# A change to a kernel

A Trainium2 kernel in raw Bass. Each change is traced through the code before it is run; then its result is given, and at the end why.

## The inputs

The reference program's inputs, by name, type and shape:

~~~text
x: float32 [8, 256, 256]
cond_1024: float32 [8, 256]
L0_cond_Wx: float32 [256, 1024]
L0_cond_Wh: float32 [256, 1024]
L0_cond_b: float32 [1024]
L1_cond_Wx: float32 [256, 256]
L1_cond_Wh: float32 [256, 256]
L1_cond_b: float32 [256]
L2_cond_gate_w: float32 [768, 4]
L2_cond_gate_b: float32 [4]
L2_cond_time_w: float32 [256, 8]
L2_cond_time_b: float32 [8]
L2_cond_ew1: float32 [4, 256, 1024]
L2_cond_eb1: float32 [4, 1024]
L2_cond_ew2: float32 [4, 1024, 256]
L2_cond_eb2: float32 [4, 256]
L2_cond_sw1: float32 [256, 1024]
L2_cond_sb1: float32 [1024]
L2_cond_sw2: float32 [1024, 256]
L2_cond_sb2: float32 [256]
L3_cond_Wx: float32 [256, 1024]
L3_cond_Wh: float32 [256, 1024]
L3_cond_b: float32 [1024]
~~~

## The kernel

This version passes the check below. Parts that the changes do not touch are left out, as marked.

~~~python
from contextlib import ExitStack
import concourse.bass as bass
from concourse import mybir
F32 = mybir.dt.float32
F16 = mybir.dt.float16
I32 = mybir.dt.int32
ALU = mybir.AluOpType
ACT = mybir.ActivationFunctionType
AX_X = mybir.AxisListType.X
P = 128
HALVES = 2
GATES = 4
PARTS = 2
GATE_COLUMN = (3, 1, 0, 2)
CANDIDATE = 3
BLOCK = 32
RNN_BATCH = 2
# ... lines 18 to 26 stand in the diff
ROOM_TRAIL = 3
MIDDLE_ROOMS = (8, 8, 7)
EIGHT = 8
# ... lines 30 to 32 left out
W_LEAST = 2.0 ** -40
def cond_residual_kernel(nc, x, cond_1024, L0_Wx, L0_Wh, L0_b, L1_Wx, L1_Wh, L1_b, gate_w, gate_b, time_w, time_b,
                         ew1, eb1, ew2, eb2, sw1, sb1, sw2, sb2, L3_Wx, L3_Wh, L3_b, out):
    B, T, D = x.shape
    E, _, H = ew1.shape
    assert D == HALVES * P and B == 8 and T % BLOCK == 0 and L0_Wh.shape == (D, GATES * D)
    BLOCKS = T // BLOCK
    TOK = BLOCK * B
    COLS = HALVES * B
# ... lines 42 to 46 left out
    FILLS = HALVES * GATES // 2
    RNN_FILL = FILLS
    EARLY_FILLS = FILLS + 1
    EARLY_BANKS = 3
# ... lines 51 to 54 left out
    LAID = 8
    def x_products_3_at(slot):
        fill, r = divmod(slot - PRODUCTS_SLOT_3, 2)
        return (fill, (2 * r, 2 * r + 1)) if 0 <= fill < FILLS else None
    MASKED = {1: SPANS[1], 2: SPANS[0]}
    def served(c, e):
        first, last = c * BLOCK, (c + 1) * BLOCK
        if e in MASKED:
            a, b_ = MASKED[e]
            if a <= first < b_:
                first = min(b_, last)
# ... lines 66 to 77 left out
    SECOND = DRAIN + len(MIDDLE_ROOMS) - 1
    UNITS = SECOND + T
# ... lines 80 to 83 left out
    def other_products(u):
        if u < DRAIN:
            return 2 * (u % LAID == RNN_LAG) + (u % LAID == RNN_LAG + 4) + (first_h3_at(u) is not None)
        slot = (u - SECOND) % BLOCK
        if 1 <= u - SECOND <= FILLS:
            return 6
        return 4 * (x_products_3_at(slot) is not None) + 2 * (slot == 1)
    def room(u):
        if DRAIN <= u <= SECOND:
            return MIDDLE_ROOMS[u - DRAIN]
# ... lines 94 to 100 stand in the diff
    xT_in = [[] for _ in range(UNITS)]
    unit = 0
    def place(need, what):
        nonlocal unit
        while left[unit] < need:
            unit += 1
        left[unit] -= need
# ... lines 108 to 114 stand in the diff
            unit = max(unit, free_from[-EARLY_BANKS])
        early_order.append((n, fill))
        if fill is None:
            xT_unit[n] = place(3, ("x", n, None, 0))
            at = xT_unit[n] + 1 + bool(act_fills[xT_unit[n] + 1])
            for k in range(HALVES):
                xT_in[at].append((n, k))
            free_from.append(at + 1)
            return
# ... lines 124 to 134 stand in the diff
                place_early(n + 1, None)
            place_early(n, fill)
# ... lines 137 to 145 stand in the diff
    for q in range(GROUPS + LAG):
        if q < GROUPS:
            items.append(("up", q))
# ... lines 149 to 151 left out
    products_in = [[] for _ in range(UNITS)]
    unit = 0
    for n in range(MMS):
# ... lines 155 to 159 left out
        while len(products_in[unit]) >= room(unit):
# ... lines 161 to 173 left out
        last = end["down", GPE * (n + 1) - 1]
        ok = n + 1 == len(RUNS) or last + 1 < begin["down", GPE * (n + 1)]
        evac_in[last + 1 if ok else last].append(n)
    evac_unit = {n: u for u, ns in enumerate(evac_in) for n in ns}
    assert all(evac_unit[FIRST_RUN[c + 1] - 1 - (e < E)] <= SECOND + BLOCK * (c - 1) + slot
               for c in range(1, BLOCKS) for e, slot in ((0, LOAD_SLOT - 1), (E, LOAD_SHARED_SLOT)))
    OCTETS = T // LAID
    act_load = [2 * len(gelu_in[u]) + 2 * len(evac_in[u]) + len(act_fills[u]) + len(xT_in[u]) + 2 * (2 <= u - SECOND < 2 + FILLS)
                + 1.6 * (0 <= u - L3_STEP - 16 < GATES) for u in range(UNITS)]
    lays_in = [[] for _ in range(UNITS)]
    for o in range(2 * OCTETS):
        first = 0 if o < OCTETS else SECOND
        i = o % OCTETS
        if i == 0:
# ... lines 188 to 193 stand in the diff
                window = [u for u in window if (u - SECOND) % BLOCK > PRODUCTS_SLOT_3 + 4 * (m + 1) + 1]
            u = min(window, key=lambda u: (act_load[u] + (1 if (u - first) % BLOCK == 2 and o > OCTETS else 0), u))
            act_load[u] += 1.6
            lays_in[u].append((o, m))
    EARLY_ROWS = (("L0_b", GATES * HALVES), ("cond", B * HALVES), ("L1_b", HALVES))
    LATE_ROWS = (("L3_b", GATES * HALVES), ("eb1", E * TILES), ("sb1", TILES), ("eb2", E * HALVES), ("sb2", HALVES))
    ROWS = {}
    at = 0
    for name, rows_ in EARLY_ROWS + LATE_ROWS:
        ROWS[name] = at
        at += rows_
    NROWS = at
    NEARLY = ROWS["L3_b"]
    VEC_AT = 2 * TOK - P
    with ExitStack() as ctx:
# ... lines 209 to 214 left out
        wx = sb("wx", [P, HALVES, GATES * D])
# ... lines 216 to 233 left out
        zeros = sb("zeros", [P, P], F16)
# ... lines 235 to 246 left out
        xz = sb("xz", [P, 2, HALVES, BLOCK, GATES, B])
# ... lines 248 to 259 left out
        x1 = sb("x1", [P, T, HALVES, B])
# ... lines 261 to 269 left out
        before = sb("before", [B, E, E])
# ... lines 271 to 288 left out
        up_ps = psum("up")
        down_ps = psum("down")
        bulk0 = psum("bulk0")
# ... lines 292 to 296 left out
        def early_bank(n, fill):
            return early_banks[EARLY_NO[n, fill] % EARLY_BANKS]
# ... lines 299 to 303 left out
        consts = sem("consts")
# ... lines 305 to 316 left out
        xT_ps, xT_ready, xz_ps, xz_ready = sem("xT_ps"), sem("xT_ready"), sem("xz_ps"), sem("xz_ready")
        fill_ps, act_fill, dve_fill, xz_loaded = sem("fill_ps"), sem("act_fill"), sem("dve_fill"), sem("xz_loaded")
# ... lines 319 to 345 left out
        Z_COLS = GATES * PARTS * B
        assert LAID * Z_COLS == 512 and BLOCK % LAID == 0
        def z_of(step, m):
            first = step % LAID * Z_COLS
# ... lines 350 to 362 left out
        def rnn_z_of(slot):
            first = slot % LAID * COLS * PARTS
            return z1[:, first:first + COLS * PARTS].rearrange("p (m a b) -> p m a b", a=PARTS, b=B)
        SUM_PIECES = [[] for _ in range(T // HALF_BLOCK)]
        for n, (a, b_) in enumerate(SPANS):
# ... lines 368 to 374 left out
        def combine(dve, n, i):
            flat = "p t h b -> p (t h) b"
            done = combined_before(n) + i
            e = ACTIVE[n][i // 2]
            a, b_ = served(n, e)
# ... lines 380 to 384 left out
            if i > 0:
                dve.wait_ge(x2_op, done)
# ... lines 387 to 392 left out
            else:
                nc.vector.tensor_tensor(acc, base, part[:, a:b_].rearrange(flat), ALU.add).then_inc(x2_op, 1)
        @block.sync
        def _(sp):
# ... lines 397 to 406 left out
            sp.dma_start(wx[:], L0_Wx.rearrange("(k p) n -> p k n", p=P)).then_inc(wx_in, 16)
# ... lines 408 to 427 left out
            def store_fills(s):
                for n, fill, j in act_fills[s]:
# ... lines 430 to 433 left out
                    sp.wait_ge(act_fill, act_filled(n, fill))
                    sp.dma_start(xz_dram[n, :, of_half].rearrange("p f c -> p (f c)"),
                                 y[:, of_half].rearrange("p e t h b -> p (e t h b)")).then_inc(fill_stored[i], 16)
            def load_xz(n):
                for i in range(STORES):
                    sp.wait_ge(fill_stored[i], 16 * (n - 1))
                sp.wait_ge(lay_ready, HALVES * (BLOCK // LAID) * (n - 1))
                sp.wait_ge(rnn_z_ready, BLOCK * (n - 1))
                sp.dma_start(xz[:, n % 2].rearrange("p m t g b -> p (m t g b)"),
                             xz_dram[n, :, 0:FILLS].rearrange("p f c -> p (f c)")).then_inc(xz_loaded, 16)
                sp.dma_start(rnn_xz[:, n % 2].rearrange("p t h b -> p (t h b)"),
                             xz_dram[n, :, RNN_FILL]).then_inc(xz_loaded, 16)
            for s in range(T):
# ... lines 447 to 454 left out
                if s == L3_STEP - 1:
                    sp.dma_start(wx[:], L3_Wh.rearrange("(k p) n -> p k n", p=P)).then_inc(wh3_in, 16)
                store_experts(s)
                if s == T - 4:
                    sp.wait_ge(wh3_split, 1)
                    sp.wait_ge(h0_z, 1)
                    sp.dma_start(wx[:], L3_Wx.rearrange("(k p) n -> p k n", p=P)).then_inc(wx_in, 16)
# ... lines 462 to 503 left out
        def _(pe):
            def mm(out_ap, lhsT, rhs, start, stop):
                return nc.tensor.matmul(out_ap, lhsT, rhs, start=start, stop=stop, skip_group_check=True)
            def tb(ap):
                return ap.rearrange("p (t b) -> p t b", b=B)
            def gate_column(gate, m):
                return GATE_COLUMN[gate] * D + m * P
            def transposes(n, bank):
                pe.wait_ge(x_in, 16 * XTILES * (n + 1))
                for k in range(HALVES):
                    for j in range(XTILES):
# ... lines 515 to 525 stand in the diff
            def lstm_step(step, w16):
                for k in range(HALVES):
                    pe.wait_ge(h_ready, HALVES * (step - 1) + k + 1)
                    for m in range(HALVES):
                        if k == 0 and step % T in (1,) + tuple(range(LAID, T, LAID)):
                            pe.wait_ge(lay_ready, HALVES * (step // LAID) + m + 1)
                        zp = z_of(step, m).rearrange("p g a b -> p g (a b)")
                        for gate in range(GATES):
                            c = gate_column(gate, m)
                            for a in range(PARTS):
                                last = mm(zp[:, gate], w16[:, a, k, c:c + P], h16[:, (step - 1) % LAID, k].rearrange("p a b -> p (a b)"),
# ... lines 537 to 539 left out
            def first_h3(n):
                c = gate_column(n % GATES, n // GATES)
                for k in range(HALVES):
                    last = mm(bulk0[:, n * B:(n + 1) * B], wx[:, k, c:c + P], cond_T()[:, k], k == 0, k == 1)
                if n == GATES * HALVES - 1:
                    last.then_inc(h0_z, 1)
            def first_h_product(fill):
                for j in range(2):
# ... lines 548 to 554 stand in the diff
            def max_spread(n):
                pe.wait_ge(w_all_ready, n + 1)
                mm(top_banks[n][:, P:P + 1], ones[0:1, :], w_all[0:1, n:n + 1], True, True).then_inc(w_top_ready, 1)
            def rnn_x_product(bank, r, rhs, first_block):
                m, k = r // HALVES, r % HALVES
                last = mm(tb(bank[:, m * TOK:(m + 1) * TOK]), w1[:, 0, k, m * P:(m + 1) * P], rhs[:, :, k, :],
                          k == 0, k == HALVES - 1 and not first_block)
                if first_block and k == HALVES - 1:
                    for j in range(HALVES):
                        last = mm(bank[:, m * TOK:m * TOK + B], w1[:, 1, j, m * P:(m + 1) * P], cond_T()[:, j],
                                  False, j == HALVES - 1)
                if r == 2 * HALVES - 1:
                    last.then_inc(fill_ps, 1)
            def rnn_x_parts(slot, parity, t, c):
# ... lines 569 to 572 left out
                if slot % LAID == 0:
                    if slot == 0 and c == 0:
                        pe.wait_ge(act_fill, act_filled(0, RNN_FILL))
                    elif slot == 0 and c == 1:
                        pe.wait_ge(act_fill, act_filled(1, RNN_FILL))
# ... lines 578 to 582 left out
                first = slot % LAID
                zb = z1[:].rearrange("p (n m c) -> p n m c", m=HALVES, c=PARTS * B)[:, first:first + RNN_BATCH]
                for k in range(HALVES):
                    of_batch = h16[:, first:first + RNN_BATCH, k].rearrange("p t a b -> p t (a b)")
                    for m in range(HALVES):
                        for a in range(PARTS):
                            last = mm(zb[:, :, m], w1_16[:, a, 0, k, m * P:(m + 1) * P], of_batch, False, False)
                return last
            def rnn_step(slot, parity, t, c):
# ... lines 592 to 594 left out
                if t > 0:
                    pe.wait_ge(rnn_h_ready, t)
                    for k in range(HALVES):
                        for m in range(HALVES):
                            for a in range(PARTS):
                                last = mm(z[:, m].rearrange("p a b -> p (a b)"),
                                          w1_16[:, a, 1, k, m * P:(m + 1) * P],
                                          rnn_h16[:, k].rearrange("p a b -> p (a b)"), False, k == a == 1)
                last.then_inc(rnn_z_ready, 1)
            def expert_products(u):
                here = products_in[u]
                for n in here:
                    kind, q = items[n // MM_PER_ITEM]
                    r, half = divmod(n % MM_PER_ITEM, 2)
                    whole = n - half in here and n - half + 1 in here
                    if whole and half == 1:
                        continue
                    at, size = half * P, TOK if whole else P
                    first, last_part = r == 0 and half == 0, r == MM_PER_ITEM // 2 - 1 and (whole or half == 1)
                    run, g = divmod(q, GPE)
                    c, e = RUNS[run]
                    if kind == "up":
                        if first:
                            if g == 0 and e == ACTIVE[c][0]:
                                pe.wait_ge(x1_ready, 2 * (c + 1))
                            if g == 0 and stores_before(e, c) == 0:
                                pe.wait_ge(expert_dma[e], 32)
                            if q >= 1:
                                pe.wait_ge(hid_ready, q)
                        j, k = divmod(r, HALVES)
                        t = c * BLOCK + half * HALF_BLOCK
                        last = mm(tb(up_ps[:, j * TOK + at:j * TOK + at + size]),
                                  up_w[:, e, k, (GROUP * g + j) * P:(GROUP * g + j + 1) * P],
                                  x1[:, t:t + size // B, k, :], k == 0 and half == 0, k == 1)
                        if last_part:
                            last.then_inc(up_done, 1)
                    else:
                        if first:
                            pe.wait_ge(hid_ready, q + 1)
                            if g == 0 and run > 0:
                                pe.wait_ge(y_evac, HALVES * run)
                        m, j = divmod(r, GROUP)
                        last = mm(down_ps[:, m * TOK + at:m * TOK + at + size],
                                  down_w[:, e, GROUP * g + j, m * P:(m + 1) * P],
                                  hid[:, q % 4, j * TOK + at:j * TOK + at + size], g == 0 and first,
                                  g == GPE - 1 and j == GROUP - 1)
                        if last_part and g == GPE - 1:
                            last.then_inc(down_done, 1)
# ... lines 643 to 648 stand in the diff
            pe.wait_ge(ident_ready, 4)
            vec_bank = down_ps[:, VEC_AT:VEC_AT + NROWS]
# ... lines 651 to 663 left out
            transposes(0, up_ps)
# ... lines 665 to 667 left out
            late = NROWS - NEARLY
            nc.tensor.transpose(vec_bank[:, NEARLY:NROWS], late_rows[0:late, :], ident[0:late, 0:late]).then_inc(vec_ps, 1)
            pe.wait_ge(wx_in, 16)
# ... lines 671 to 677 stand in the diff
                if fill == 2:
                    transposes(1, up_ps)
            max_spread(1)
            pe.wait_ge(w1_in, 32)
            for r in range(2 * HALVES):
                rnn_x_product(bulk0, r, x1[:, 0:BLOCK], True)
            pe.wait_ge(wh_split, 1)
            def early_products(u):
                for kind, n, fill, r in early_in[u]:
                    item = EARLY_NO[n, fill]
                    if r == 0 and item >= EARLY_BANKS:
                        n_b, fill_b = early_order[item - EARLY_BANKS]
# ... lines 690 to 700 stand in the diff
                    tokens = x1[:, n * BLOCK:(n + 1) * BLOCK]
                    if r == 0 and fill == 0:
                        pe.wait_ge(xT_ready, HALVES * (n + 1))
# ... lines 704 to 710 stand in the diff
                    pe.wait_ge(expert_dma[0], 32)
                    pe.wait_ge(act_fill, act_filled(*LAST_BULK))
                if EARLY_END - 1 <= u <= EARLY_END + 2:
                    for i in range((ROOM_FIRST - len(products_in[u]) - 2 * len(early_in[u])) // 2):
                        mm(bulk0[:, 0:TOK], ones[:], up_w[:, 0, 0, 0:TOK], True, True)
                if LAST_UNIT < u < UNITS - 1:
                    for i in range(3):
                        mm(up_ps[:, 0:TOK], ones[:], up_w[:, 0, 0, 0:TOK], True, True)
            LAST_UNIT = max(evac_unit.values())
            def mod_products():
                pe.wait_ge(gate_params_in, 64)
                pe.wait_ge(silu_ready, 1)
                for n in range(HALVES):
                    mm(bulk0[0:B, 0:2 * E], silu[:, n * B:(n + 1) * B], time_w_sb[:, n, :], n == 0, False)
                mm(bulk0[0:B, 0:2 * E], ones[0:1, 0:B], time_b_sb[0:1, :], False, True).then_inc(mod_ps, 1)
            logits = bulk0[0:B, 0:E]
            def logits_of_sums():
# ... lines 728 to 730 left out
                mm(logits, ones[0:1, 0:B], gate_b_sb[0:1, :], True, False)
                for n in range(3):
                    for k in range(HALVES):
                        mm(logits, sums[:, n, k * B:(k + 1) * B], span_w[:, n, k], False, False)
                for n, w in enumerate((2, 3, 2)):
# ... lines 736 to 745 stand in the diff
                if 0 < s < T:
                    lstm_step(s, wh16)
# ... lines 748 to 786 left out
            for fill in range(FILLS):
                m, f = divmod(fill, 2)
                first = (m * GATES + 2 * f) * B
# ... lines 790 to 804 left out
            for fill in range(FILLS):
                x_products_0(start_banks[fill], fill, 0, EIGHT).then_inc(mid_ps, 1)
# ... lines 807 to 821 left out
            for s in range(T):
# ... lines 823 to 829 left out
                if slot == 0 and n > 0:
                    pe.wait_ge(xz_ready, FILLS * (XB + n + 1))
                if slot == 1 and n > 0:
                    out_transposes(n - 1)
                if 1 <= s <= FILLS:
# ... lines 835 to 838 left out
                    x_products_0(bulk[(s - 1) % 2], s - 1, EIGHT, BLOCK).then_inc(rest_ps, 1)
                if not last_block:
                    if slot == PRODUCTS_SLOT_3:
                        pe.wait_ge(rest_act, FILLS)
# ... lines 843 to 845 left out
                    if x_products_3_at(slot) is not None:
                        fill, rs = x_products_3_at(slot)
                        if fill >= 2 and rs[0] == 0:
                            pe.wait_ge(xz_ready, FILLS * (XB + n + 1) + fill - 1)
# ... lines 850 to 856 left out
        def _(act):
# ... lines 858 to 862 left out
            def first_gates():
                for m in range(HALVES):
                    last = nc.scalar.activation(cell[:, m, 1:1 + GATES].rearrange("p g b -> p (g b)"),
                                                xz[:, 0, m, 0].rearrange("p g b -> p (g b)"),
# ... lines 867 to 873 left out
            def lay(o, m):
                lstm, i = divmod(o, OCTETS)
                n, at = divmod(LAID * i, BLOCK)
                if i > 1:
                    act.wait_ge(zs_ready, HALVES * z_before(LAID * (o - 1)))
                if at == 0 and lstm == 0:
                    if n == 1:
# ... lines 881 to 886 stand in the diff
                    act.wait_ge(xz_ready, FILLS * (n - 1) + 2 * (m + 1))
                source = xz[:, n % 2, m, at:at + LAID].rearrange("p t g b -> p (t g) b")
                nc.scalar.activation(z_banks[o % 2][m][:].rearrange("p (c a b) -> p c a b", a=PARTS, b=B),
                                     source[:, :, None, :].to_broadcast([P, LAID * GATES, PARTS, B]), ACT.Identity,
                                     scale=lay_scale[:, 2 * lstm:2 * lstm + 1]).then_inc(lay_ready, 1)
            def split_high_3(gate):
# ... lines 893 to 895 left out
                nc.scalar.activation(wh16_3[:, 0, :, cols], wx[:, :, cols], ACT.Identity, scale=factor[:, 2:3]
# ... lines 897 to 907 left out
            def expert_steps(u):
                for n in evac_in[u]:
# ... lines 910 to 914 left out
                    for m in range(HALVES):
                        bias = column("eb2", HALVES * e + m) if e < E else column("sb2", m)
                        nc.scalar.activation(y[:, e, :, m, :],
                                             down_ps[:, m * TOK:(m + 1) * TOK].rearrange("p (t b) -> p t b", b=B),
                                             ACT.Identity, bias=bias).then_inc(y_evac, 1)
# ... lines 920 to 931 left out
            def load_row(name, to, at, signal):
                src = {"L0_b": L0_b.rearrange("(j p) -> j p", p=P),
# ... lines 934 to 940 left out
                act.dma_start(to[at:at + src.shape[0], :], src).then_inc(signal, 16)
            for name, _ in EARLY_ROWS:
                load_row(name, early_rows, ROWS[name], early_rows_in)
            for name, _ in LATE_ROWS:
# ... lines 945 to 967 stand in the diff
            def take_xT(n, k, bank):
                if k == 0:
                    act.wait_ge(xT_ps, n + 1)
                nc.scalar.copy(x1[:, n * BLOCK:(n + 1) * BLOCK, k, :].rearrange("p t b -> p b t"),
                               bank[:, k * TOK:(k + 1) * TOK].rearrange("p (b t) -> p b t", t=BLOCK)).then_inc(xT_ready, 1)
            take_xT(0, 0, up_ps)
            take_xT(0, 1, up_ps)
            act.wait_ge(half_b_ready, 1)
            act.wait_ge(scales_ready, 1)
            for gate in range(GATES):
                cols = slice(gate * D, (gate + 1) * D)
# ... lines 979 to 992 stand in the diff
            lstm_cell(0)
            for m in range(HALVES):
                lay(0, m)
            for j in range(2):
                take_fill(0, RNN_FILL, j)
            def split_rnn_high(which):
                act.wait_ge(scales_ready, 2)
                nc.scalar.activation(w1_16[:, 0, which], w1[:, which], ACT.Identity, scale=up_scale[:, 1:2]
                                     ).then_inc(first_high, 1)
            for s in range(T + RNN_LAG):
# ... lines 1003 to 1006 left out
                if s == 1:
                    split_rnn_high(0)
# ... lines 1009 to 1024 stand in the diff
                    split_high_3(s - L3_STEP - 16)
                if s == MOD_STEP:
# ... lines 1027 to 1034 left out
            def take_0(bank, fill, a, b_):
                for j in range(2):
                    m, gate = fill // 2, 2 * (fill % 2) + j
                    source = bank[:, j * TOK + a * B:j * TOK + b_ * B].rearrange("p (t b) -> p t b", b=B)
# ... lines 1039 to 1046 left out
            for fill in range(FILLS - 1):
                act.wait_ge(mid_ps, fill + 1)
                take_0(start_banks[fill], fill, 0, EIGHT).then_inc(mid_act, 1)
            def take_out(n):
# ... lines 1051 to 1053 left out
                nc.scalar.copy(out_rows[:].rearrange("p j d -> p (j d)"), bulk0[:]).then_inc(out_ready, 1)
            def take_last(half):
# ... lines 1056 to 1059 left out
                nc.scalar.copy(out_rows[:, half, 0:width], bulk0[:, half * D:half * D + width]).then_inc(out_ready, 1)
            act.wait_ge(mid_act, FILLS - 1)
# ... lines 1062 to 1064 left out
            for s in range(T):
# ... lines 1066 to 1072 left out
                if 2 <= s < 2 + FILLS:
                    act.wait_ge(rest_ps, s - 1)
                    take_0(bulk[s % 2], s - 2, EIGHT, BLOCK).then_inc(rest_act, 1)
# ... lines 1076 to 1084 left out
        def _(dve):
# ... lines 1086 to 1102 left out
            def top_power(n):
                one = slice(n, n + 1)
                dve.wait_ge(w_top_ready, n + 1)
                done = chain(nc.vector.tensor_scalar(w_pow[:, one], top_banks[n][:, P:P + 1], W_LEAST, None, ALU.max))
                dve.wait_ge(scale_chain, done)
                return chain(nc.vector.tensor_scalar(w_pow[:, one].bitcast(I32), w_pow[:, one].bitcast(I32), 0x7F800000,
                                                     None, ALU.bitwise_and))
            def inverse_power(n, done):
                one = slice(n, n + 1)
                dve.wait_ge(scale_chain, done)
                done = chain(nc.vector.reciprocal(w_inv[:, one], w_pow[:, one]))
# ... lines 1114 to 1118 left out
            def find_scales(n, done):
                one = slice(n, n + 1)
                dve.wait_ge(scale_chain, done)
# ... lines 1122 to 1125 left out
                if n == 1:
                    done = chain(last)
                    dve.wait_ge(scale_chain, done)
# ... lines 1129 to 1151 left out
            def h_high(step, slot, m):
                dve.wait_ge(cell_tanh, HALVES * step + m + 1)
                nc.vector.tensor_tensor(h_seq[:, slot, m], o_scaled[:, m], tanh_c[:, m], ALU.mult).then_inc(h_parts, 1)
                nc.vector.tensor_tensor(h16[:, step % LAID, m, 0], o_scaled[:, m], tanh_c[:, m], ALU.mult).then_inc(h_parts, 1)
# ... lines 1156 to 1190 left out
            def take_gate(bank, to, fill, j, bias, tokens=BLOCK):
                m, gate = fill // 2, 2 * (fill % 2) + j
                half = (None, ALU.add) if gate == 0 else (0.5, ALU.add, ALU.mult)
                return nc.vector.tensor_scalar(
                    to[:, 0:tokens, gate, :],
                    bank[:, j * TOK:j * TOK + tokens * B].rearrange("p (t b) -> p t b", b=B),
                    column(bias, HALVES * GATE_COLUMN[gate] + m), *half)
# ... lines 1198 to 1204 stand in the diff
                if 0 in gates:
                    dve.wait_ge(xz_ps, FILLS * n + fill + 1)
                for j in gates:
                    last = take_gate(bulk[fill % 2], xz[:, parity, fill // 2], fill, j, bias)
                if 1 in gates:
                    last.then_inc(xz_ready, 1)
            def next_products(n, slot, parity, bias, first, per_fill):
                for gate in range(2):
                    fill, r = divmod(slot - first - gate, per_fill)
                    if 0 <= fill < FILLS and r == 0:
# ... lines 1215 to 1233 left out
            def take_vec(part, first, last):
                dve.wait_ge(vec_ps, part + 1)
                nc.vector.tensor_copy(vec[:, first:last], down_ps[:, VEC_AT + first:VEC_AT + last]).then_inc(vec_ready, 1)
# ... lines 1237 to 1248 left out
            halve_b(0, "L0_b")
            max_of_row(0)
            find_scales(0, find_power(0))
            for gate in range(GATES):
# ... lines 1253 to 1256 left out
                    find_max(1, w1[:].rearrange("p w k n -> p (w k n)"))
                    halve_b(1, "L3_b")
# ... lines 1259 to 1266 stand in the diff
            def split_rnn_low(which):
                dve.wait_ge(first_high, GATES + which + 1)
                split_low(up_scale[:, 1:2], w1[:, which], w1_16[:, :, which]).then_inc(w1_split, 1)
            def prepare_l3(i):
                if 1 <= i <= HALVES * GATES:
# ... lines 1272 to 1274 left out
                    nc.vector.tensor_reduce(w_max_of[:, i - 1:i], wx[:, k, gate * D:(gate + 1) * D], AX_X, ALU.max,
                                            apply_absolute_value=True).then_inc(max_parts, 1)
                elif i == 9:
                    dve.wait_ge(h0_z, 1)
                    nc.vector.tensor_copy(first_h3_sb[:], bulk0[:, 0:GATES * COLS]).then_inc(h0_copied, 1)
# ... lines 1280 to 1301 left out
            def start_x1(c, half):
                of_block, tokens = piece(c, half)
                dve.wait_ge(h_parts, PARTS * HALVES * tokens.stop)
# ... lines 1305 to 1307 left out
            def end_x1(c, half):
                of_block, tokens = piece(c, half)
                dve.wait_ge(x1_part, 2 * c + half + 1)
                dve.wait_ge(rnn_tanh, tokens.stop)
# ... lines 1312 to 1315 left out
            def prepare_gate(s):
# ... lines 1317 to 1326 left out
                elif i == 3:
                    dve.wait_ge(mod_ps, 1)
                    nc.vector.tensor_scalar(mod[:, 0:E], bulk0[0:B, 0:E], 1.0, None, ALU.add)
                    nc.vector.tensor_copy(mod[:, E:2 * E], bulk0[0:B, E:2 * E]).then_inc(mod_ready, 1)
# ... lines 1331 to 1352 left out
            def last_tokens(s):
                of_block, tokens = piece(BLOCKS - 1, 1)
# ... lines 1355 to 1380 left out
            for s in range(T + RNN_LAG):
                n, slot = divmod(s, BLOCK)
                parity, lstm, last_block = n % 2, s < T, n >= BLOCKS - 1
# ... lines 1384 to 1423 left out
            nc.vector.tensor_tensor(logits, bulk0[0:B, 0:E], mod[:, 0:E], ALU.mult).then_inc(logits_taken, 1)
            dve.wait_ge(logits_taken, 1)
            done = then(nc.vector.tensor_tensor(logits, logits, mod[:, E:2 * E], ALU.add))
            dve.wait_ge(g_chain, done)
            done = then(nc.vector.reduce_max(gs[:, 40:41], logits, AX_X))
            nc.vector.tensor_tensor(gt, of_i, of_j, ALU.is_gt)
            done_eq = then(nc.vector.tensor_tensor(eq, of_i, of_j, ALU.is_equal))
            dve.wait_ge(g_chain, done)
            nc.vector.tensor_scalar(shifted, logits, gs[:, 40:41], None, ALU.subtract).then_inc(g_shifted, 1)
            dve.wait_ge(g_chain, done_eq)
            done = then(nc.vector.tensor_tensor(eq, eq, before[:], ALU.mult))
            dve.wait_ge(g_chain, done)
            done = then(nc.vector.tensor_tensor(count, gt, eq, ALU.add))
            dve.wait_ge(g_chain, done)
            done_rank = then(nc.vector.reduce_sum(rank, count, AX_X))
            dve.wait_ge(g_tanh, 1)
            done = then(nc.vector.tensor_scalar(gs[:, 32:36], gs[:, 12:16], -1.0, 1.0, ALU.mult, ALU.add))
            dve.wait_ge(g_chain, done)
            done = then(nc.vector.reciprocal(gs[:, 36:40], gs[:, 32:36]))
            dve.wait_ge(g_chain, done)
            done = then(nc.vector.scalar_tensor_tensor(score, gs[:, 12:16], 1.0, gs[:, 36:40], ALU.add, ALU.mult))
            dve.wait_ge(g_chain, done)
            done_top = then(nc.vector.scalar_tensor_tensor(top, rank, 2.0, score, ALU.is_lt, ALU.mult))
            done = then(nc.vector.reduce_sum(gs[:, 41:42], score, AX_X))
            dve.wait_ge(g_chain, done_top)
            done = then(nc.vector.reduce_sum(gs[:, 42:43], top, AX_X))
            dve.wait_ge(g_chain, done)
            done = then(nc.vector.scalar_tensor_tensor(gs[:, 43:44], gs[:, 41:42], 1e-8, gs[:, 42:43], ALU.mult, ALU.add))
            dve.wait_ge(g_chain, done)
            done = then(nc.vector.reciprocal(gs[:, 44:45], gs[:, 43:44]))
            dve.wait_ge(g_chain, done)
# ... lines 1455 to 1457 left out
            first = x2[:, 0]
# ... lines 1459 to 1468 left out
            def add_shared(part_0):
                a, b_ = tokens_0[part_0]
                nc.vector.tensor_tensor(first[:, a:b_].rearrange(flat_b), y_back[E][:, a:b_].rearrange(flat_b),
                                        x1[:, a:b_].rearrange(flat_b), ALU.add).then_inc(x2_base, 1)
            def weigh(part_0, i):
                a, b_ = tokens_0[part_0]
# ... lines 1475 to 1484 left out
            def add_weighed(part_0, i):
                a, b_ = tokens_0[part_0]
# ... lines 1487 to 1509 left out
            dve.wait_ge(mid_ps, FILLS)
# ... lines 1511 to 1514 left out
            def take_x3(n, a, b_):
                if n > 0:
                    dve.wait_ge(out_ps, n)
                dve.wait_ge(h_parts, PARTS * HALVES * (T + n * BLOCK + b_))
# ... lines 1519 to 1523 left out
            def take_x3_last(half):
                a, b_ = half * HALF_BLOCK, (half + 1) * HALF_BLOCK
# ... lines 1526 to 1528 left out
                dve.wait_ge(h_parts, PARTS * HALVES * (2 * T - BLOCK + b_))
# ... lines 1530 to 1564 left out
        def _(pool):
            nc.gpsimd.memset(ones[:], 1.0).then_inc(consts, 1)
            nc.gpsimd.memset(zeros[:], 0.0).then_inc(consts, 1)
# ... lines 1568 to 1586 left out
~~~

## The check

Each version is built for the chip and then run in the instruction-level simulator with its race detector on. The run must end, and the outputs must be finite and agree with the reference within bounds. A version can fail by a data race, a semaphore race, a deadlock, NaN or inf, wrong values, a read of memory that it has not written, or a refusal by the build. The simulator fills memory that was never written with NaN and refuses most reads of bytes that still belong to an earlier tile. The race detector takes semaphore waits and drains, with what follows from them, as order. Queue order serves between TensorE's matmuls and transposes, except in the row-tile case below; on another engine it does not order a compute instruction's write after an earlier compute instruction's read, whatever the distance. It also counts as data races, when nothing orders them, two engines on one PSUM bank and 32-partition quadrant, reads included; two matmuls from different row tiles of one tiling mode into one bank and quadrant; and two Pool instructions in which different Q7 cores both read or both write the same 16 partitions, the cores being counted from each operand's start partition. A wait on an engine's compute instruction covers its earlier compute instructions. Most reads of SBUF or PSUM bytes last written under another tensor's name are refused, padding included.

## Change 1, to the kernel above

~~~diff
--- before.py
+++ after.py
@@ -18,9 +18,9 @@
 RNN_LAG = RNN_BATCH
 GROUP = 2
 PRODUCTS_SLOT_3 = 20
-LOAD_SLOT = 7
-LOAD_SHARED_SLOT = 12
-COMBINE_SLOT = 10
+LOAD_SLOT = 8
+LOAD_SHARED_SLOT = 15
+COMBINE_SLOT = 12
 HALF_BLOCK = BLOCK // 2
 ROOM_FIRST = 6
 ROOM_SECOND = 7
@@ -94,7 +94,7 @@
         if T <= u < DRAIN:
             return ROOM_TRAIL if u > T else 0
         return max((ROOM_FIRST if u < SECOND else ROOM_SECOND) - other_products(u), 0) if u > 0 else 0
-    left = [room(u) for u in range(UNITS)]
+    left = [room(u) + {1: 1.5, 2: 0.5}.get(u, 0) for u in range(UNITS)]
     early_in = [[] for _ in range(UNITS)]
     xT_unit, fill_unit = {}, {}
     act_fills = [[] for _ in range(UNITS)]
@@ -108,7 +108,7 @@
         early_in[unit].append(what)
         return unit
     early_order, free_from = [], []
-    xT_unit[1] = -3
+    xT_unit[0], xT_unit[1] = -3, 2
     def place_early(n, fill):
         nonlocal unit
         if len(early_order) >= EARLY_BANKS:
@@ -124,11 +124,13 @@
         if fill == 0:
             unit = max(unit, xT_unit[n] + 3)
         for r in range(2 * HALVES):
-            fill_unit[n, fill] = place(2, ("fill", n, fill, r))
+            fill_unit[n, fill] = place(1.5 if n == 0 else 2, ("fill", n, fill, r))
         at = fill_unit[n, fill] + 1
         for j in range(2):
             act_fills[at].append((n, fill, j))
         free_from.append(at + 1)
+    for fill in range(FILLS):
+        place_early(0, fill)
     for n in range(1, BLOCKS):
         for fill in range(EARLY_FILLS):
             if fill == 2 and n + 1 < BLOCKS:
@@ -137,9 +139,9 @@
     EARLY_END = unit + 1
     EARLY_NO = {item: n for n, item in enumerate(early_order)}
     def act_filled(n, fill):
-        return fill // 2 + 1 if n == 0 else EARLY_FILLS * (n - 1) + fill + 4
-    def dve_filled(fill):
-        return fill // 2 + 1
+        return min(fill, 3) + 1 if n == 0 else 8 + EARLY_FILLS * (n - 1) + fill + 1
+    def act_taken(n, fill):
+        return 4 + fill + 1 if n == 0 else act_filled(n, fill)
     LAG = 1
     MM_PER_ITEM = 2 * GROUP * HALVES
     items = []
@@ -188,6 +190,8 @@
             continue
         for m in range(HALVES):
             window = list(range(first + LAID * (i - 1) + 1, first + LAID * i - 1))
+            if o == 1:
+                window = [u for u in window if u >= fill_unit[0, 2 * m + 1] + 1]
             if o == OCTETS + 1:
                 window = [u for u in window if u >= first + 3 + 2 * m]
             if o > OCTETS and i % (BLOCK // LAID) == 0:
@@ -515,11 +519,11 @@
                         last = nc.tensor.transpose(bank[:, (XTILES * k + j) * P:(XTILES * k + j + 1) * P],
                                                    x_rows[:, j, k * P:(k + 1) * P], ident[:])
                 last.then_inc(xT_ps, 1)
-            def x_product(bank, fill, r, rhs, done, first=True):
+            def x_product(bank, fill, r, rhs, done, first=True, a=0, b_=BLOCK):
                 j, k = r // HALVES, r % HALVES
                 m, gate = fill // 2, 2 * (fill % 2) + j
                 c = gate_column(gate, m)
-                last = mm(tb(bank[:, j * TOK:(j + 1) * TOK]), wx[:, k, c:c + P], rhs[:, :, k, :],
+                last = mm(tb(bank[:, j * TOK + a * B:j * TOK + b_ * B]), wx[:, k, c:c + P], rhs[:, a:b_, k, :],
                           k == 0 and first, k == HALVES - 1)
                 if r == 2 * HALVES - 1:
                     last.then_inc(done, 1)
@@ -548,7 +552,7 @@
                     c = gate_column(2 * (fill % 2) + j, fill // 2)
                     for k in range(HALVES):
                         mm(start_banks[fill][:, j * TOK:j * TOK + B], wh[:, k, c:c + P], cond_T()[:, k],
-                           j == k == 0, False)
+                           False, False)
             def max_row(n):
                 pe.wait_ge(w_max_ready, n + 1)
                 nc.tensor.transpose(top_banks[n][0:1, 0:P], w_max[:, n:n + 1], ident[:]).then_inc(w_row_ps, 1)
@@ -643,6 +647,12 @@
             pe.wait_ge(consts, 1)
             for n in range(WARM_PRODUCTS):
                 mm(up_ps[:, 0:P], ones[:], ones[:], True, True)
+            def write_zeros(fill):
+                mm(start_banks[fill][:].rearrange("p (n c) -> p n c", c=P), zeros[:],
+                   zeros[:, None, :].to_broadcast([P, 4, P]), True, True)
+            pe.wait_ge(consts, 2)
+            for fill in range(FILLS):
+                write_zeros(fill)
             def keep_warm():
                 mm(bulk0[:, 0:TOK], ones[:], wh[:, 0, 0:TOK], True, True)
             pe.wait_ge(early_rows_in, 16 * len(EARLY_ROWS))
@@ -671,7 +681,7 @@
             pe.wait_ge(xT_ready, HALVES)
             for fill in range(FILLS):
                 for r in range(2 * HALVES):
-                    x_product(start_banks[fill], fill, r, x1[:, 0:BLOCK], fill_ps, False)
+                    x_product(start_banks[fill], fill, r, x1[:, 0:BLOCK], fill_ps, False, 0, EIGHT)
                 if fill == 1:
                     pe.wait_ge(vec_ready, 2)
                     max_row(1)
@@ -690,11 +700,13 @@
                         if fill_b is None:
                             pe.wait_ge(xT_ready, HALVES * (n_b + 1))
                         else:
-                            pe.wait_ge(act_fill, act_filled(n_b, fill_b))
+                            pe.wait_ge(act_fill, act_taken(n_b, fill_b))
                     elif r == 0 and item == 0:
                         pe.wait_ge(act_fill, act_filled(0, RNN_FILL))
                     elif r == 0 and item == 1:
                         pe.wait_ge(scales_ready, 2)
+                    elif r == 0 and item == 2:
+                        pe.wait_ge(xT_ready, 2 * HALVES)
                     if kind == "x":
                         transposes(n, early_bank(n, None))
                         continue
@@ -704,7 +716,7 @@
                     if fill == RNN_FILL:
                         rnn_x_product(early_bank(n, fill), r, tokens, False)
                     else:
-                        x_product(early_bank(n, fill), fill, r, tokens, fill_ps)
+                        x_product(early_bank(n, fill), fill, r, tokens, fill_ps, True, EIGHT if n == 0 else 0, BLOCK)
             LAST_BULK = [item for n, item in enumerate(early_order) if n % EARLY_BANKS == 0][-1]
             def fill_gap(u):
                 if u == EARLY_END - 1:
@@ -736,10 +748,8 @@
                     for k in range(HALVES):
                         mm(logits, last_sums[:, n, k * B:(k + 1) * B], span_w[:, w, k], False, False)
             def zero_bank(fill):
-                pe.wait_ge(consts, 2)
                 pe.wait_ge(zs_ready, HALVES * z_before(T))
-                mm(start_banks[fill][:].rearrange("p (n c) -> p n c", c=P), zeros[:],
-                   zeros[:, None, :].to_broadcast([P, 4, P]), True, True)
+                write_zeros(fill)
             for s in range(T + RNN_LAG):
                 n, slot = divmod(s, BLOCK)
                 parity, lstm, last_block = n % 2, s < T, n >= BLOCKS - 1
@@ -881,6 +891,8 @@
                         act.wait_ge(act_fill, act_filled(1, 3))
                     elif n > 1:
                         act.wait_ge(xz_loaded, 32 * (n - 1))
+                elif n == 0 and at == LAID and lstm == 0:
+                    act.wait_ge(act_fill, act_taken(0, 2 * m + 1))
                 elif n == 0 and at == LAID and lstm == 1:
                     act.wait_ge(rest_act, 2 * (m + 1))
                 elif at == 0 and n > 0:
@@ -945,23 +957,25 @@
                 load_row(name, late_rows, ROWS[name] - NEARLY, late_rows_in)
             act.wait_ge(consts, 1)
             load_gelu_tables()
-            def take_fill(n, fill, j):
-                bank = early_bank(n, fill) if n > 0 else bulk0 if fill == RNN_FILL else start_banks[fill]
+            def take_fill(n, fill, j, first=False):
+                bank = bulk0 if fill == RNN_FILL and n == 0 else start_banks[fill] if first else early_bank(n, fill)
                 if j == 0:
-                    act.wait_ge(fill_ps, EARLY_FILLS * n + fill + 1)
+                    act.wait_ge(fill_ps, fill + 1 if n == 0 and (first or fill == RNN_FILL) else
+                                EARLY_FILLS + fill + 1 if n == 0 else EARLY_FILLS * n + FILLS + fill + 1)
                     if n > 2:
                         act.wait_ge(fill_stored[fill // 2], 16 * (n - 2))
-                source = bank[:, j * TOK:(j + 1) * TOK].rearrange("p (t b) -> p t b", b=B)
+                a, b_ = (0, EIGHT) if first else (EIGHT if n == 0 and fill < FILLS else 0, BLOCK)
+                source = bank[:, j * TOK + a * B:j * TOK + b_ * B].rearrange("p (t b) -> p t b", b=B)
                 m, gate = fill // 2, 2 * (fill % 2) + j
                 to = fill_to(n, fill)
                 if fill == RNN_FILL:
                     last = nc.scalar.activation(to[:, :, j, :], source, ACT.Identity, bias=column("L1_b", j))
                 elif gate == 0:
-                    last = nc.scalar.activation(to[:, :, gate, :], source, ACT.Identity,
+                    last = nc.scalar.activation(to[:, a:b_, gate, :], source, ACT.Identity,
                                                 bias=column("L0_b", HALVES * GATE_COLUMN[gate] + m))
                 else:
                     at_b = HALVES * GATE_COLUMN[gate] + m
-                    last = nc.scalar.activation(to[:, :, gate, :], source, ACT.Identity,
+                    last = nc.scalar.activation(to[:, a:b_, gate, :], source, ACT.Identity,
                                                 bias=half_b[:, 0, at_b:at_b + 1], scale=0.5)
                 if j == 1:
                     last.then_inc(act_fill, 1)
@@ -979,14 +993,13 @@
                 factor = up_scale if gate == CANDIDATE else up_half
                 nc.scalar.activation(wh16[:, 0, :, cols], wh[:, :, cols], ACT.Identity, scale=factor[:, 0:1]
                                      ).then_inc(first_high, 1)
-            for j in range(2):
-                take_fill(0, 0, j)
+            for fill in range(2):
+                for j in range(2):
+                    take_fill(0, fill, j, True)
             load_scale(gate_scale, 0)
             for j in range(2):
-                take_fill(0, 2, j)
-            for k in range(HALVES):
-                take_xT(1, k, up_ps)
-            act.wait_ge(dve_fill, dve_filled(3))
+                take_fill(0, 2, j, True)
+            act.wait_ge(dve_fill, 1)
             act.wait_ge(act_fill, act_filled(0, 2))
             act.wait_ge(cell_zero, 1)
             first_gates()
@@ -1009,16 +1022,18 @@
                     split_rnn_high(1)
                 if s == 2:
                     load_scale(rnn_scale, 1)
+                    for k in range(HALVES):
+                        take_xT(1, k, up_ps)
                 if s == T - 1:
                     load_scale(gate_scale, 2)
                 r = rnn_at(s)
                 if r is not None:
                     rnn_step(*r)
+                for fill in act_fills[s]:
+                    take_fill(*fill)
                 if s < T:
                     for octet in lays_in[s]:
                         lay(*octet)
-                for fill in act_fills[s]:
-                    take_fill(*fill)
                 for n_x, k in xT_in[s]:
                     take_xT(n_x, k, early_bank(n_x, None))
                 if 0 <= s - L3_STEP - 16 < GATES:
@@ -1198,7 +1213,7 @@
             def take_fill(fill, j):
                 if j == 0:
                     dve.wait_ge(fill_ps, fill + 1)
-                last = take_gate(start_banks[fill], xz[:, 0, fill // 2], fill, j, "L0_b")
+                last = take_gate(start_banks[fill], xz[:, 0, fill // 2], fill, j, "L0_b", EIGHT)
                 if j == 1:
                     last.then_inc(dve_fill, 1)
             def take_xz(n, fill, parity, bias, gates=(0, 1)):
@@ -1259,8 +1274,6 @@
                 dve.wait_ge(first_high, gate + 1)
                 last = split_low(gate_factor(0, gate), wh[:, :, cols], wh16[:, :, :, cols])
             last.then_inc(wh_split, 1)
-            for j in range(2):
-                take_fill(1, j)
             max_of_row(1)
             for j in range(2):
                 take_fill(3, j)
~~~

### Trace

1. Hunks in order.
- Load and combine slots move (7/12/10 to 8/15/12).
- `left` gains 1.5 at unit 1 and 0.5 at unit 2.
- `xT_unit[0]` is added. Block 0 gets four early items of need 1.5.
- `act_filled` is renumbered, `dve_filled` goes, `act_taken` comes.
- `lays_in` narrows the window for o == 1.
- `x_product` gets a token range.
- `first_h_product` never starts a group. `write_zeros` clears the four `start_banks` first.
- The first PE fills cover tokens 0..7. The early ones cover 8..31 of block 0.
- Early waits use `act_taken`, and item 2 waits on `xT_ready`.
- `lay` waits for octet 1.
- ACT takes fills 0, 1, 2 for 8 tokens, and DVE takes only fill 3.
- `take_xT(1)` moves to s == 2, and fills precede lays within a step.

2. Placement by hand. `left[1]` = 6 + 1.5 = 7.5. `left[2]` = 6 - 2 + 0.5 = 4.5, since 2 % 8 == RNN_LAG. `left[3]` = 6, if `first_h3_at`, left out, is None there.
- Fill 0 takes 6 at unit 1.
- Fill 1 takes 1.5 at unit 1 and 4.5 at unit 2.
- Fill 2 takes 6 at unit 3.
- Fill 3 is item 3: `free_from[-3]` is 3, and unit 3 is empty, so it goes to unit 4.

ACT takes them at s = 2, 3, 4, 5. The o == 1 window is units 1..6. For m = 0 it becomes 3..6, for m = 1 it becomes 5..6. Neither is empty.

3. Does `fill_ps` count right? The first fills give 1..4 and the RNN fill in bulk0 gives 5. The early block 0 items give 6..9, and block 1 starts at 10. `take_fill` waits `fill + 1` for first and RNN (1..3, 5), `EARLY_FILLS + fill + 1` = 6..9 for the rest, and 5 + 4 + 0 + 1 = 10 for (1, 0). For the last block n the same formula steps by 5. DVE waits `fill + 1` = 4 for fill 3. All of them agree.

4. Does `act_fill` count right? ACT gives 1, 2, 3, then the RNN fill 4: `min(4, 3) + 1` = 4. The early block 0 items give 5..8, matching `4 + fill + 1`. (1, 0) gives 9, matching `8 + 0 + 0 + 1`. The `lay` wait `act_filled(1, 3)` is 12. DVE increments `dve_fill` once, and ACT waits for 1. These numbers hold.

5. Are the start banks initialised? `write_zeros` uses start=True over 4 x 128 = 512 columns, after `consts` 2, so the zeros tile is written first. The Trainium skill's page on PSUM says such a matmul clears the bits and then sets them on what it writes. `first_h_product` with False then adds onto zero in 8 columns, and `x_product(..., False, 0, EIGHT)` adds into 64 columns per j. A `max_row(0)` in one of these banks would spoil it. The list `top_banks` is left out, so this place cannot be judged further. The operands are fp16 in SBUF and the output is fp32 in PSUM, one bank wide.

6. Who reads xz too early? `first_gates` and `lay(0, m)` read tokens 0 and 0..7. ACT waits `dve_fill` 1 and `act_fill` 3 first, and this also orders ACT's write of the z banks after both readers. `lay(1, 0)` reads tokens 8..15 of fills 0 and 1 and waits 6. `lay(1, 1)` waits 8. Both are issued after the takes, because fills now precede lays and the window starts at `fill_unit + 1`. `lay(2, m)` reads tokens 16..23 at s >= 9, after that wait for 8 on ACT's own queue. ACT therefore never waits on a take behind it.

7. Early banks at the start. Item 0 waits `act_fill` 4 for bulk0. Item 1 waits `scales_ready` 2, now at unit 1. ACT also waits for it at s == 1 in `split_rnn_high(0)` if its first line is like the printed `act.wait_ge(scales_ready, 2)`, which it is. DVE's producer lies in left-out lines; nothing printed puts it behind PE's early products. Item 2 at unit 3 waits `xT_ready` 4, given by ACT at s == 2, whose own need `xT_ps` 2 comes from startup. Item 3 at unit 4 waits 5, given at ACT s = 2. No cycle appears.

8. Is x1 safe? PE reads x1 tokens 8..31 of block 0 up to unit 4. `start_x1(0, 0)` waits `h_parts` of 4 * 16 = 64. That h follows PE's step 15 through ACT, and PE's step 15 follows the early products. `take_xT(1)` writes another block, and (1, 0) waits `xT_ready` 4 before reading it.

9. Does the later bank rotation hold? Four items shift it. With N blocks the early list has 6N - 3 items, last index 6N - 4, which is 2 mod 3. The last item, (N-1, RNN_FILL), is now in bank 2. The new `xT_ready` wait marks that bank as the one holding `transposes(1, up_ps)`. Before, the last index was 6N - 8, 1 mod 3, and bank 2's last item was fill 2. `LAST_BULK` is now index 6N - 6, fill 2, so its wait does not cover the last item. ACT reads the last item at F + 1, where F = EARLY_END - 1. The first expert product into `up_ps` waits only `x1_ready` and `expert_dma`. If it stands at F + 1, PE could overwrite up_ps before ACT's read.

10. Following that question: PE's `lstm_step(s)` waits `h_ready` of s - 1, hence ACT's tanh of s - 1. That covers ACT's work of step s - 2. So products from F + 3 on are safe. The first unit of the expert products is set in lines left out (155 to 159). `fill_gap` pads units F to F + 3 with warm matmuls, which fits a late start as well as an early one. This stays open.

11. Slots. LOAD_SLOT - 1 = 7 loosens the evacuation assert, as does 15. COMBINE_SLOT 12 leaves 8 slots before PRODUCTS_SLOT_3 = 20. With two pieces per routed expert and one for the shared expert, up to three routed experts and the shared one fit in slots 12..19. The consumers' lines are left out. `store_fills` now sees n = 0 entries; its filter is left out, but it had to exclude n = 1 already, since `load_xz(2)` waits only 16.

12. Weighing. Counters, windows and first-block reads agree throughout. The riskiest new access that closes is `lay(1, m)` on xz tokens 8..15, closed by `act.wait_ge(act_fill, act_taken(0, 2 * m + 1))`. The one possible fault is a data race on up_ps at the end of the early fills, and it depends on an unseen start unit. The forecast leans narrowly to a pass, with that race as the alternative.

Verdict before the run: it passes the check (chance of passing: 57 in 100).

### Result

The version failed with a data race.

~~~text
PsumBankConflict: PSUM bank conflict (core 0): Activation READ(up) and the earlier PE WRITE(up) both use PSUM bank 5, partitions 0-31, and nothing orders them: the earlier instruction is PE instruction #2933 and engine Activation is only synchronized with PE instructions through #2930.
Prior Instruction I-3610 :  PE Matmult out=[dt.float32@up_set+256:[[512, 128], [1, 256]]] in=[dt.float32@x1_set:[[4096, 128], [16, 32], [1, 8]], dt.float32@up_w_set+128:[[10240, 128], [1, 128]]] start_tensor_calc=True stop_tensor_calc=False tile_size=(128, 128) tile_position=(0, 0) 
Current Instruction I-24664 : ACT Activation wait:S[fill_stored2]>=80 out=[dt.float32@y_set+2048:[[2560, 128], [16, 32], [1, 8]]] in=[dt.float32@up_set:[[512, 128], [1, 256]], dt.float32@vec_set+24:[[128, 128], [1, 1]], 1, 0] func=ActivationFunctionType.Identity 
~~~

## Trying a fix

Step 9 found it: the read of `up` waiting `fill_stored2` at 80 = 16 * (7 - 2) is `take_fill` of (7, RNN_FILL), and PE #2933 is item 0's r = 2 product. `q == 0` needs an `act_fill` wait; `fill_gap`, a unit earlier, could deadlock.

~~~diff
--- before.py
+++ after.py
@@ -624,4 +624,6 @@
                             if g == 0 and stores_before(e, c) == 0:
                                 pe.wait_ge(expert_dma[e], 32)
+                            if q == 0:
+                                pe.wait_ge(act_fill, act_filled(BLOCKS - 1, RNN_FILL))
                             if q >= 1:
                                 pe.wait_ge(hid_ready, q)
~~~

The wait asks for 8 + 5 * 6 + 4 + 1 = 43, and the takes total 3 + 1 + 4 + 35 = 43, so both halves are read before `up_ps` is rewritten. Activation depends on PE only through #2930, likely just ahead of the first product, so a deadlock is unlikely. The unseen readers behind the moved load and combine slots could still hide a second fault, which keeps the odds moderate. Chance of passing: 75 in 100.

The patched version passed the check.

The run confirms that the `q == 0` wait closes the race without a deadlock; the patched version was not run on a chip. It cures the fault. Count 43 also covers the earlier takes on ACT's queue, that of item number 43 in the neighbouring bank included, so no further printed place needs mending. The deadlock in `fill_gap` was not tried.

## Why change 1 failed

The kernel before was protected by an accident of order: number 38 was the last item in `up_ps`, and `fill_gap` waited for number 39, whose take follows it on ACT's queue. Now it waits for number 42, before number 44. The calls that put `fill_gap` ahead of the first "up" product stand in left-out lines. The two accesses in the message touch different columns, so the check's rule on two engines in one bank and quadrant decides there. The r = 0 product, earlier on PE's queue, writes columns that the take reads, so a take that comes after it also reads wrong values. By the Trainium skill's PSUM page, where the two accesses overlap in time a chip raises `PSUM_COLLISION` and the reader mostly gets wrong data.

The trace in hindsight. Step 9 found the fault. Step 10 then let it go as "This stays open", and step 12 forecast a pass although it named the unseen start unit.

A late start is spacing and not order, unless some wait carries it. The printed q = 0 path of an "up" item has no `act_fill` wait, and even `hid_ready` is waited for there only under `if q >= 1`. Step 10's own sum clears products only from F + 3 on. The padding `ROOM_FIRST - len(products_in[u]) - 2 * len(early_in[u])` over F to F + 3 subtracts expert products in those very units, so it provides for them there. Step 10 read it as fitting either case.

Step 9 also stopped at the old last item of bank 2. Asking which wait had covered fill 2 in bank 2 would have led to the old `LAST_BULK`, number 39 of 0 to 40, and shown that the change removed that cover.

To carry over. When items are added to a round-robin over PSUM banks, recount which item is the last in each bank. Then find the wait, or the chain of waits, by which each bank's next user follows that item's read, since distance in units alone is no order.
